# A change to a kernel

A Trainium2 kernel in raw Bass. Each change is traced through the code before it is run; then its result is given, and at the end why.

## The inputs

From the reference program:

~~~python
kernel_name = 'mk_macaron_d1_jaxref_r4_75b678'
_drawn_inputs = setup_inputs
def setup_inputs(seed: int=0):
    np.random.seed(seed)
    _w = jnp.asarray
    def _L0_attn_setup():
        import jax, jax.numpy as jnp
        import numpy as np
        D_MODEL = 256
        D_K = 256
        B = 4
        T = 512
        key = jax.random.key(seed)
        k_x, k_q, k_k, k_v = jax.random.split(key, 4)
        s = 1.0 / np.sqrt(D_MODEL)
        return {'x': jax.random.normal(k_x, (B, T, D_MODEL), dtype=jnp.float32), 'Wq': jax.random.normal(k_q, (D_MODEL, D_K), dtype=jnp.float32) * s, 'Wk': jax.random.normal(k_k, (D_MODEL, D_K), dtype=jnp.float32) * s, 'Wv': jax.random.normal(k_v, (D_MODEL, D_K), dtype=jnp.float32) * s}
    _L0_attn_in = _L0_attn_setup()
    def _L0_ffn_setup():
        import jax, jax.numpy as jnp
        import numpy as np
        BLOCK = 16
        _GRID = jnp.array([0.0, 0.5, 1.0, 1.5, 2.0, 3.0, 4.0, 6.0], dtype=jnp.float32)
        _MID = jnp.array([0.25, 0.75, 1.25, 1.75, 2.5, 3.5, 5.0], dtype=jnp.float32)
        def fp4_quant_dequant(x):
            shape = x.shape
            xb = x.reshape(shape[:-1] + (shape[-1] // BLOCK, BLOCK))
            scale = jnp.max(jnp.abs(xb), axis=-1, keepdims=True) / 6.0
            scale = jnp.maximum(scale, jnp.float32(1e-12))
            xn = xb / scale
            idx = jnp.searchsorted(_MID, jnp.abs(xn))
            q = _GRID[idx] * jnp.sign(xn) * scale
            return q.reshape(shape)
        def fp4_linear(x, w):
            xq = fp4_quant_dequant(x)
            wq = fp4_quant_dequant(w)
            return jnp.einsum('bsk,nk->bsn', xq, wq)
        key = jax.random.key(seed)
        k1, k2, k3, k4 = jax.random.split(key, 4)
        H, I = (256, 704)
        x = jax.random.normal(k1, (4, 1024, H), dtype=jnp.float32)
        w_gate = jax.random.normal(k2, (I, H), dtype=jnp.float32) * 0.02
        w_up = jax.random.normal(k3, (I, H), dtype=jnp.float32) * 0.02
        w_down = jax.random.normal(k4, (H, I), dtype=jnp.float32) * 0.02
        return {'x': x, 'w_gate': w_gate, 'w_up': w_up, 'w_down': w_down}
    _L0_ffn_in = _L0_ffn_setup()
    _d = {'L0_attn_x': _L0_attn_in['x'], 'L0_attn_Wq': _L0_attn_in['Wq'], 'L0_attn_Wk': _L0_attn_in['Wk'], 'L0_attn_Wv': _L0_attn_in['Wv'], 'L0_ffn_w_gate': _L0_ffn_in['w_gate'], 'L0_ffn_w_up': _L0_ffn_in['w_up'], 'L0_ffn_w_down': _L0_ffn_in['w_down']}
    _x0 = _d['L0_attn_x']
    _d['L0_attn_x'] = jax.random.normal(jax.random.fold_in(jax.random.key(seed), 1), (4, 2048, 256), dtype=_x0.dtype)
    del _x0
    return _d
def setup_inputs(seed=0):
    import zlib
    import numpy as np
    out = dict(_drawn_inputs(seed))
    spreads = {}
    factors = {}
    for name, (base, spread) in spreads.items():
        noise = np.random.default_rng([zlib.crc32(name.encode()), seed]).standard_normal(out[name].shape)
        drawn = base * np.exp(spread * noise) if base else spread * noise
        out[name] = jnp.asarray(drawn.astype(out[name].dtype))
    for name, factor in factors.items():
        out[name] = (out[name] * factor).astype(out[name].dtype)
    return out
~~~

## The kernel

This version passes the check below. Parts that the changes do not touch are left out, as marked.

~~~python
import concourse.bass as bass
from concourse import mybir
from contextlib import ExitStack
def macaron_block_kernel(nc, x_in, wq_in, wk_in, wv_in, wg_in, wu_in, wd_in, out):
    f32, f16, bf16, i32, i16 = (mybir.dt.float32, mybir.dt.float16, mybir.dt.bfloat16, mybir.dt.int32,
                                mybir.dt.int16)
    ALU, ACT, AX = mybir.AluOpType, mybir.ActivationFunctionType, mybir.AxisListType
    P = 128
    B, T, D = x_in.shape
    F = wg_in.shape[0]
    NT = B * T // P
    TB = T // P
    NP = NT // 2
    BL = 16
    XB, HB = D // BL, F // BL
    KT = D // P
    FT, FR = F // P, F % P
    RT = 2 * F // P
    GT = 4
# ... lines 20 to 22 left out
    SCALE_MIN = 1e-12
    SIXTH = 1.0 / 6.0
    Z_DOWN = D ** -0.5
    SPLIT9 = 2.0 ** 15 + 1.0
    CODE = 2.0 ** -14
# ... lines 28 to 31 left out
    X_UP, W_UP, Q_UP = 2.0 ** 10, 2.0 ** 13, 2.0 ** 3
# ... lines 33 to 35 left out
    Y_UP = 2.0 ** 6
    P_LN = 15.0 * 0.6931471805599453
    NEG = -3.0e38
    W_MIN, M_MIN = 2.0 ** -100, 2.0 ** -60
# ... lines 40 to 45 left out
    with ctx:
        def sb(name, shape, dt):
            return ctx.enter_context(nc.sbuf_tensor(name, shape, dt))
        def sem(name):
            return ctx.enter_context(nc.semaphore(name))
        x_sb = sb("x_sb", [P, NT * D], f32)
        wguT = sb("wguT", [P, 2, RT, KT, P], f16)
# ... lines 53 to 55 left out
        id16 = sb("id16", [P, P], f16)
        id32 = sb("id32", [P, P], f32)
        mask = sb("mask", [P, P], f32)
        cst = sb("cst", [P, 8], f32)
# ... lines 60 to 64 left out
        C_G, C_U, C_D, C_V, C_M = range(5)
# ... lines 66 to 68 left out
        def carve(cols, dt=f32):
            words = cols if dt in (f32, i32) else (cols + 1) // 2
            words += -words % 8
            v = arena[:, at[0]:at[0] + words]
            at[0] += words
            assert at[0] <= ARENA, at[0]
            return (v if dt == f32 else v.bitcast(dt))[:, 0:cols]
# ... lines 76 to 136 left out
        dn = carve(2 * F, i16)
        FW = F + FR
        dq16 = carve(2 * 2 * FW, f16).rearrange("p (l t f) -> p l t f", l=2, t=2)
        wq_raw, wk_raw, wv_raw = (carve(KT * D) for _ in range(3))
        wqT, wkT = (carve(KT * D) for _ in range(2))
        NB1, NB2 = RT * XB, 2 * HB
        wam, wsc, wri, wsp, wsd = (carve(NB1) for _ in range(5))
        wsh, wsl = (carve(NB1, f16) for _ in range(2))
        dam, dsc, dri, dsp, dsd = (carve(NB2) for _ in range(5))
        dsh, dsl = (carve(NB2, f16) for _ in range(2))
        am = carve(5)
        gam = carve(4)
        gpw = carve(4)
        gin = carve(4)
# ... lines 151 to 157 stand in the diff
        wy = carve(RT * D)
        ps = ctx.enter_context(nc.psum_tensor("ps", [P, 8, 512], f32))
        psf = ps.rearrange("p a c -> p (a c)")
        ps_gate, ps_up = ([psf[:, 1536 * u + F * k:1536 * u + F * (k + 1)] for u in range(2)] for k in range(2))
        GU_CUTS = (0, 512, 1024, 2 * F)
        ps_dn = [ps[:, 6 + u, 0:D] for u in range(2)]
        ps_m = ps[:, 7, :]
        ps_s = ps[:, 0:6, :].rearrange("p a c -> p (a c)")
        ps_o = ps[:, 6, 0:D]
        ps_a, ps_b = ps[:, 7, :], ps[:, 5, :]
# ... lines 168 to 175 stand in the diff
        w_tr, w_peak = sem("columns_transposed"), sem("column_maxima")
        d_qhi = sem("wd_q_hi")
        w_floor, w_pow, w_inv, w_cst = sem("w_floor"), sem("w_pow"), sem("w_inv"), sem("w_cst")
        w_s, w_rin, w_y, w_n, w_c, w_g, w_sp, w_sd, w_sh, w_sl, w_q = (
# ... lines 180 to 186 stand in the diff
        v_hi, m_floor = sem("wv_hi"), sem("m_floor")
        x_mean, x_sqs, x_ve, x_rstd, x_nr, x_z, x_amax, x_s, x_rin, x_sd, x_sh, x_sl, x_y, x_n, x_c, x_g, x_q = (
            sem("x_" + n) for n in ("mean", "squares", "var_eps", "rstd", "mean_rstd", "z", "amax", "scale", "rin", "sd",
                                    "shi", "slo", "y", "cells", "codes", "g", "q"))
        x_T = [sem(f"x_T{k}_landed") for k in range(2)]
        g_mm, u_mm = sem("gate_product"), sem("up_product")
# ... lines 193 to 196 left out
        h_T = [sem(f"h_T{k}_landed") for k in range(4)]
# ... lines 198 to 200 left out
        aux_mm, aux_hi, aux_lo = sem("aux_product"), sem("aux_hi"), sem("aux_lo")
        s_mm, s_mask, s_cmax, s_max, s_bias = (sem(n) for n in ("scores", "scores_masked", "chunk_max", "scores_max", "exp_bias"))
        p_exp, p_hi, p_lo = sem("exp_done"), sem("prob_hi"), sem("prob_lo")
        pT_hi, pT_lo = ({c: sem(f"prob_{n}_landed_{c}") for c in P_CAP} for n in ("hi", "lo"))
        z_T, pv = sem("z_T_landed"), sem("pv_product")
        o_rec, o_fac, o_add = sem("rowsum_inverse"), sem("out_factor"), sem("attention_added")
        keys_z, keys_v = sem("keys_z_copied"), sem("keys_v_copied")
# ... lines 208 to 224 stand in the diff
        X_SLOT = (7, 9, 11, 13)
        FIRST, END = LAG, TB + LAG
# ... lines 227 to 266 left out
        x_dram = x_in.rearrange("b (t p) d -> p (b t) d", p=P)
# ... lines 268 to 276 left out
        def sp_h_T(n, w):
# ... lines 278 to 280 left out
            nc.sync.dma_start_transpose(hT[w].rearrange("p (c r) -> p c r", r=P), hq[w % 2]).then_inc(h_T[w], 16)
        def sp_pair(gp, odd, first=False, x2=True, free=None):
            if not first:
                sp_h_T(gp * 2 - 1, (2 * odd - 1) % 4)
            if x2:
                sp_x_T(gp + 2, odd)
# ... lines 287 to 296 stand in the diff
                nc.sync.wait_ge(w_q, 2 * k + pl + 1)
                c0 = pl * RT * D
                nc.sync.dma_start_transpose(wguT[:, pl, t0:t1].rearrange("p t k c -> p (t k) c"),
                                            wq16[:, c0 + t0 * D:c0 + t1 * D]).then_inc(w_T[k], 16)
# ... lines 301 to 329 left out
        def sp_p_T(b, i, pl):
# ... lines 331 to 333 left out
                nc.sync.wait_ge(pv, before(b, i) + 1)
# ... lines 335 to 359 stand in the diff
                for pl, c0, c1, w in ((0, 0, FW, WD_HI), (1, 0, FW, WD_LO), (0, FR, F, WD_HI_SHIFTED)):
                    sp.dma_start_transpose(wdT[:, w:w + (c1 - c0) // P, t * P:(t + 1) * P], dq16[:, pl, t, c0:c1]
                                           ).then_inc(d_T, 16)
            sp_x_T(2, 0)
# ... lines 364 to 369 stand in the diff
                    sp_h_T(2 * k, 2 * k % 4)
# ... lines 371 to 461 left out
        def pool_pair(gp, odd, x3=True, x4=True, z1=False):
# ... lines 463 to 474 left out
        def _(pool):
# ... lines 476 to 486 left out
            for v in (id16[:], id32[:]):
                g.affine_select(out=v, in_=v, compare_op=ALU.not_equal, fill=1.0, base=0, pattern=[[-1, P]],
                                channel_multiplier=1)
# ... lines 490 to 495 stand in the diff
            pool_x_y(2)
# ... lines 497 to 524 left out
        def act_x_mean(q, p, par):
            if isinstance(q, int) and q >= 2:
                nc.scalar.wait_ge(x_nr, q - 1)
            for t in range(2):
                i = nc.scalar.activation(xjunk[t], x_sb[:, bass.ds((p * 2 + t) * D, D)], ACT.Copy, scale=-1.0 / D,
                                         accum_out=xnm[par][:, t:t + 1])
            i.then_inc(x_mean, 1)
        def act_x_squares(q, p, par):
# ... lines 533 to 537 left out
            for t in range(2):
                i = nc.scalar.activation(xjunk[2 + t], x_sb[:, bass.ds((p * 2 + t) * D, D)], ACT.Square,
                                         bias=xnm[par][:, t:t + 1], accum_out=xsq[par][:, t:t + 1])
            i.then_inc(x_sqs, 1)
        def act_x_z(q, p):
# ... lines 543 to 547 left out
            for t in range(2):
                i = nc.scalar.activation(xz[:, t * D:(t + 1) * D], x_sb[:, bass.ds((p * 2 + t) * D, D)], ACT.Identity,
                                         bias=col(xnr, t), scale=col(xr, t))
            i.then_inc(x_z, 1)
        def act_x_n(q):
            nc.scalar.wait_ge(x_y, q + 1)
            if not isinstance(q, int) or q >= 1:
                nc.scalar.wait_ge(x_c, q)
            nc.scalar.activation(xn, xy, ACT.Copy, scale=CELLS / (CODE * Z_DOWN), bias=-0.5).then_inc(x_n, 1)
        def act_silu(n, u):
            nc.scalar.wait_ge(g_mm, n + 1)
            if not isinstance(n, int) or n >= 2:
                nc.scalar.wait_ge(h_h, n - 1)
            nc.scalar.activation(sg[u], ps_gate[u], ACT.Silu,
                                 scale=cst[:, C_G:C_G + 1]).then_inc(h_silu, 1)
# ... lines 563 to 567 left out
        def act_h_c(n, u):
# ... lines 569 to 571 left out
            nc.scalar.activation(hc[u], hn[u], ACT.Copy, scale=0.25 * CODE, bias=0.125 * CODE).then_inc(h_c, 1)
        def act_h_fc(gp, odd):
# ... lines 574 to 576 left out
            nc.scalar.activation(hfc[odd], hpw, ACT.Identity, scale=cst[:, C_D:C_D + 1]).then_inc(h_fc, 1)
        def act_x_c(q):
# ... lines 579 to 586 stand in the diff
                act_h_n(a - 1, 1)
            if x4:
                act_x_mean(gp + 4, p + 4, odd)
# ... lines 590 to 616 left out
        def aux_src(u, bank=ps_a):
            return bank if u < KT else bank.rearrange("p (t d) -> p t d", d=D)
        def act_aux_hi(a, u, slot, par, bank=ps_a):
# ... lines 620 to 668 left out
        def _(act):
            def w_n_part(k):
                nt, r, _ = w_views(k)
                act.wait_ge(w_y, k + 1)
                nc.scalar.activation(wn[:, r].rearrange("p (t j b) -> p t j b", j=BL, b=XB),
                                     wy[:, r].rearrange("p (t b j) -> p t j b", j=BL, b=XB), ACT.Copy, scale=CELLS,
                                     bias=-0.5).then_inc(w_n, 1)
            def w_c_part(k):
                _, r, _ = w_views(k)
# ... lines 678 to 713 stand in the diff
                if first == ATTENTION:
                    act_attention(act)
                    continue
# ... lines 717 to 737 stand in the diff
                    if not first and k == NP - 3:
# ... lines 739 to 746 left out
        V = nc.vector
        def dve_x_amax(q):
            V.wait_ge(x_z, q + 1)
            V.tensor_reduce(xam.rearrange("p (t b) -> p t b", t=2), xz.rearrange("p (t b j) -> p t b j", t=2, j=BL),
                            axis=AX.X, op=ALU.max, apply_absolute_value=True).then_inc(x_amax, 1)
        def dve_x_s(q):
            V.wait_ge(x_amax, q + 1)
            V.tensor_scalar(xs, xam, X_S, SCALE_MIN / CODE, ALU.mult, ALU.max).then_inc(x_s, 1)
        def dve_x_rin(q):
            V.wait_ge(x_s, q + 1)
            V.reciprocal(xri, xs).then_inc(x_rin, 1)
        def dve_x_y(q):
            V.wait_ge(x_rin, q + 1)
            V.tensor_tensor(xy.rearrange("p (t j b) -> p t b j", t=2, j=BL),
                            xz.rearrange("p (t b j) -> p t b j", t=2, j=BL),
                            xri.rearrange("p (t b) -> p t b", t=2).unsqueeze(3).to_broadcast([P, 2, XB, BL]),
                            ALU.mult).then_inc(x_y, 1)
        def dve_x_sd(q):
            V.wait_ge(x_s, q + 1)
            V.scalar_tensor_tensor(xsd, xs, SPLIT9, xs, ALU.mult, ALU.subtract).then_inc(x_sd, 1)
        def dve_x_sh(q):
            V.wait_ge(x_sd, q + 1)
            V.scalar_tensor_tensor(xsh, xs, SPLIT9, xsd, ALU.mult, ALU.subtract).then_inc(x_sh, 1)
        def dve_x_sl(q):
            V.wait_ge(x_sh, q + 1)
            V.tensor_tensor(xsl, xs, xsh, ALU.subtract).then_inc(x_sl, 1)
        def dve_x_c(q):
            V.wait_ge(x_n, q + 1)
            V.tensor_scalar(xc, xn, 0.25 * CODE, 0.125 * CODE, ALU.mult, ALU.add).then_inc(x_c, 1)
        def dve_x_g(q):
            V.wait_ge(x_c, q + 1)
            V.tensor_scalar(xc.bitcast(i16), xc.bitcast(i16), ROUND_CODE, ROUND_CODE, ALU.add, ALU.subtract
                            ).then_inc(x_g, 1)
        def dve_x_q(q, pl, done=None):
# ... lines 781 to 791 left out
        def dve_h(n, u):
            V.wait_ge(u_mm, n + 1)
            V.wait_ge(h_silu, n + 1)
            if not isinstance(n, int) or n >= 2:
                V.wait_ge(h_y, n - 1)
            V.scalar_tensor_tensor(h[u], ps_up[u], cst[:, C_U:C_U + 1], sg[u], ALU.mult, ALU.mult).then_inc(h_h, 1)
# ... lines 798 to 801 left out
        def dve_h_s(n, u):
            V.wait_ge(h_amax, n + 1)
            V.tensor_scalar(hs[u], ham[u], SIXTH, SCALE_MIN, ALU.mult, ALU.max).then_inc(h_s, 1)
        def dve_h_rin(n, u):
            V.wait_ge(h_s, n + 1)
            V.reciprocal(hri[u], hs[u]).then_inc(h_rin, 1)
# ... lines 808 to 837 left out
        def dve_h_q(gp, u, landed):
# ... lines 839 to 842 left out
            V.tensor_tensor(hq[u].rearrange("p (l j b) -> p l j b", l=2, j=BL),
                            hc[u].rearrange("p (j b) -> p j b", j=BL).unsqueeze(1).to_broadcast([P, 2, BL, HB]),
                            hsp2.rearrange("p (l u b) -> p l u b", l=2, u=2)[:, :, u].unsqueeze(2
                            ).to_broadcast([P, 2, BL, HB]), ALU.mult).then_inc(h_q, 1)
        def dve_res(gp, odd, u, tile):
            V.wait_ge(d_mm, 2 * gp + u + 1)
            V.wait_ge(h_fc, gp + 1)
            xs_ = x_sb[:, bass.ds(tile * D, D)]
            V.scalar_tensor_tensor(xs_, ps_dn[u], hfc[odd][:, u:u + 1], xs_, ALU.mult, ALU.add).then_inc(res, 1)
        def dve_last_add(i):
# ... lines 853 to 859 stand in the diff
            if start is None:
                dve_res(gp - 2, odd, 0, p * 2 - 4)
# ... lines 862 to 923 left out
        def dve_aux_lo(a, u, slot, par, bank=ps_a):
# ... lines 925 to 987 left out
        def dve_attention(dve):
# ... lines 989 to 994 left out
            for s in range(FIRST, END - 2):
                dve_slot(B - 1, s, last=True)
# ... lines 997 to 1017 stand in the diff
                V.tensor_scalar(wn[:, r].bitcast(f16), wn[:, r], 0.25 * CODE, 0.125 * CODE, ALU.mult, ALU.add
                                ).then_inc(w_c, 1)
            def w_grid(k):
                _, r, _ = w_views(k)
                dve.wait_ge(w_c, k + 1)
                V.tensor_scalar(wn[:, r], wn[:, r], ROUND_CODE, ROUND_CODE, ALU.add, ALU.subtract).then_inc(w_g, 1)
            def w_q_part(k):
# ... lines 1025 to 1053 stand in the diff
            def d_planes(pl, sc, done):
                V.tensor_tensor(dq16[:, pl, :, 0:F].rearrange("p t (j b) -> p t j b", j=BL),
                                dn.bitcast(f16).rearrange("p (t j b) -> p t j b", t=2, j=BL),
                                sc.rearrange("p (t b) -> p t b", t=2).unsqueeze(2).to_broadcast([P, 2, BL, HB]),
                                ALU.mult).then_inc(done, 1)
# ... lines 1059 to 1156 stand in the diff
                V.tensor_scalar(wv_hi, wvr, gup[:, 3:4], None, ALU.mult).then_inc(v_hi, 1)
# ... lines 1158 to 1165 stand in the diff
                dve.wait_ge(m_pow, 1)
                V.tensor_scalar(min_.bitcast(i32), mpw.bitcast(i32), -1, INV_BITS, ALU.mult, ALU.add).then_inc(m_inv, 1)
                V.tensor_scalar(cst[:, C_M:C_M + 1], mpw, 1.0 / (X_UP * Y_UP) / D ** 0.5, None, ALU.mult)
# ... lines 1169 to 1176 left out
            for first in PHASES:
# ... lines 1178 to 1180 left out
                if first:
                    for i in (TB - 2, TB - 1):
                        dve.wait_ge(pT_hi[color(i)], landed(B - 1, i))
                        dve.wait_ge(pT_lo[color(i)], landed(B - 1, i))
                if first:
                    dve_h(2 * first, 0)
                    dve_h_amax(2 * first, 0)
# ... lines 1188 to 1199 stand in the diff
                for k in range(NP - 6, NP):
# ... lines 1201 to 1213 left out
                for j in range(3, 0, -1):
                    dve_res(first + NP - (j + 1) // 2, j <= 2, j % 2, NT - j)
                    if not first:
                        for u in {3: (0, 1), 2: (2, 3)}.get(j, ()):
# ... lines 1218 to 1242 stand in the diff
                if c == 2:
                    i.then_inc(u_mm, 1)
        def pe_pair(gp, qd, par, start=None):
            for u in range(2):
                n, k = 2 * gp + u, None if start is None else 2 * start + u
                pe_gate_up(gp, qd, par, u, k)
                if k == 4:
                    if gp < NP:
                        nc.tensor.wait_ge(d_T, 96)
                        nc.tensor.wait_ge(m_floor, 1)
                    else:
                        nc.tensor.wait_ge(o_add, NT + 1)
# ... lines 1255 to 1261 stand in the diff
            steps = [(kt, xl, wl) for kt in range(KT) for xl, wl in ((0, 0), (0, 1), (1, 0))]
            for s, (kt, xl, wl) in enumerate(steps):
                i = nc.tensor.matmul(psf[:, 1536 * u + lo:1536 * u + hi], xv[:, u, xl, kt, :], wguT[:, wl, lo // P:hi // P, kt, :],
# ... lines 1265 to 1343 left out
        def pe_attention(pe):
# ... lines 1345 to 1349 left out
            for s in range(FIRST, END):
# ... lines 1351 to 1355 left out
                if s == END - 2:
                    pe_gate_up(NP + 1, NP // 2, 1, 1, 3)
# ... lines 1358 to 1366 stand in the diff
                nc.tensor.matmul(peak_all(r), ones[0:1, :], peak[r][0:1, 0:PEAKS[r][0]], start=True, stop=True
# ... lines 1368 to 1373 stand in the diff
                    for k in range(KT):
# ... lines 1375 to 1400 stand in the diff
                    pe_pair(i * 2 + (first + 4), i + (first // 2 + 2), 0)
# ... lines 1402 to 1409 left out
                if not first:
                    pe_aux(1, 1, NS - 1, ps_a0[1])
# ... lines 1412 to 1418 stand in the diff
_INS = ["L0_attn_x", "L0_attn_Wq", "L0_attn_Wk", "L0_attn_Wv", "L0_ffn_w_gate", "L0_ffn_w_up", "L0_ffn_w_down"]
# ... lines 1420 to 1434 left out
~~~

## The check

Each version is built for the chip and then run in the instruction-level simulator with its race detector on. The run must end, and the outputs must be finite and agree with the reference within bounds. A version can fail by a data race, a semaphore race, a deadlock, NaN or inf, wrong values, a read of memory that it has not written, or a refusal by the build. The simulator fills memory that was never written with NaN and refuses most reads of bytes that still belong to an earlier tile. The race detector takes semaphore waits and drains, with what follows from them, as order. Queue order serves between TensorE's matmuls and transposes, except in the row-tile case below; on another engine it does not order a compute instruction's write after an earlier compute instruction's read, whatever the distance. It also counts as data races, when nothing orders them, two engines on one PSUM bank and 32-partition quadrant, reads included; two matmuls from different row tiles of one tiling mode into one bank and quadrant; and two Pool instructions in which different Q7 cores both read or both write the same 16 partitions, the cores being counted from each operand's start partition. A wait on an engine's compute instruction covers its earlier compute instructions. Most reads of SBUF or PSUM bytes last written under another tensor's name are refused, padding included.

## Change 1, to the kernel above

~~~diff
--- before.py
+++ after.py
@@ -151,7 +151,7 @@
         gup = carve(4)
         mam, mgm, mpw, min_, mup = (carve(1) for _ in range(5))
         ones = carve(P)
-        peak = [carve(2) for _ in range(3)]
+        peak = [carve(2) for _ in range(4)]
         assert at[0] <= keys_end
         at[0] = keys_end
         w_raw = carve(RT * D)
@@ -168,8 +168,8 @@
         ps_a0 = [ps[:, k, :] for k in (1, 2, 4, 5)]
         ld_gate, ld_mid, ld_up, ld_down, ld_q, ld_k, ld_v = (
             sem(f"loaded_{n}") for n in ("gate", "gate_and_up", "up", "down", "q", "k", "v"))
-        X_PARTS = [(0, GT), (GT, TB)] + [(b * TB, (b + 1) * TB) for b in range(1, B)]
-        ld_x = [sem(f"loaded_x{k}") for k in range(len(X_PARTS))]
+        ld_gate_b = sem("loaded_gate_second_part")
+        ld_x = [sem(f"loaded_x{k}") for k in range(4)]
         consts_made = sem("consts_made")
         id_zeroed = sem("id_zeroed")
         w_amax, w_col, w_gmax = sem("w_amax"), sem("w_col"), sem("w_gmax")
@@ -180,7 +180,7 @@
             sem("w_" + n) for n in ("scale", "rin", "y", "cells", "codes", "g", "sp", "sd", "shi", "slo", "q"))
         d_amax, d_s, d_rin, d_y, d_n, d_c, d_g, d_sp, d_sd, d_sh, d_sl, d_q = (
             sem("wd_" + n) for n in ("amax", "scale", "rin", "y", "cells", "codes", "g", "sp", "sd", "shi", "slo", "q"))
-        w_T, d_T = [sem(f"w_T{k}_landed") for k in range(2)], sem("wd_T_landed")
+        w_T, d_T = [sem(f"w_T{k}_landed") for k in range(3)], sem("wd_T_landed")
         qk_tr, qk_ev, m_done, m_amax, m_pow, m_inv, m_up, m_hi, m_lo = (
             sem("m_" + n) for n in ("qk_transposed", "qk_evacuated", "product", "amax", "pow", "inv", "up",
                                     "hi", "lo"))
@@ -208,17 +208,17 @@
         stored = sem("stored")
         def blocks(v, tiles, n):
             return v.rearrange("p (t j b) -> p t b j", t=tiles, j=BL)
-        W_PIECES = ((0, FT), (FT, RT))
+        W_PIECES = ((0, 4), (4, 8), (8, RT))
         def w_views(k):
             t0, t1 = W_PIECES[k]
             a, b, c0, c1 = t0 * D, t1 * D, t0 * XB, t1 * XB
             return t1 - t0, slice(a, b), slice(c0, c1)
-        PEAKS = ((2, 4, 3), (2, 6, 2), (1, 6, 1))
-        def peak_row(r):
-            n, bank, columns = PEAKS[r]
-            return ps[0:1, bank, 0:columns * P]
+        PEAKS = ((1, 4, 2, slice(0, P + FR)), (1, 3, 2, slice(FR, 2 * P)), (2, 6, 2, slice(0, 2 * P)),
+                 (1, 6, 1, slice(0, P)))
+        def peak_row(r, columns):
+            return ps[0:1, PEAKS[r][1], columns]
         def peak_all(r):
-            n, bank, columns = PEAKS[r]
+            n, bank, columns, _ = PEAKS[r]
             return ps[:, bank, columns * P:columns * P + n]
         def col(v, c, rows=P):
             return v[0:rows, c:c + 1]
@@ -287,10 +287,9 @@
             if free is not None:
                 nc.sync.wait_ge(pv, free)
             sp_h_T(gp * 2, 2 * odd)
-        def sp_load_x(eng, k):
-            t0, t1 = X_PARTS[k]
-            eng.dma_start(x_sb[:, t0 * D:t1 * D].rearrange("p (t d) -> p t d", d=D),
-                          x_dram[:, t0:t1, :]).then_inc(ld_x[k], 16)
+        def load_x(eng, p):
+            eng.dma_start(x_sb[:, p * 2 * D:(p + 1) * 2 * D].rearrange("p (t d) -> p t d", d=D),
+                          x_dram[:, p * 2:(p + 1) * 2, :]).then_inc(ld_x[p if p < 2 else 2 + p % 2], 16)
         def sp_w_T(k):
             t0, t1 = W_PIECES[k]
             for pl in range(2):
@@ -335,25 +334,32 @@
             nc.sync.dma_start_transpose(pT[c][pl][:, 0:i + 1, :], pq[i % 2][pl][:, 0:w]).then_inc((pT_hi, pT_lo)[pl][c], 16)
         wr = w_raw.rearrange("p (t k) -> p t k", k=D)
         G1 = FT * P
-        def sp_load_gate(eng):
-            eng.dma_start(wr[:, 0:FT, :], wg_in[0:G1, :].rearrange("(t p) k -> p t k", p=P)).then_inc(ld_gate, 16)
-            eng.dma_start(wr[0:FR, FT, :], wg_in[G1:F, :]).then_inc(ld_mid, 16)
-        def act_load_up(eng):
-            eng.dma_start(wr[:, FT + 1:RT, :], wu_in[P - FR:F, :].rearrange("(t p) k -> p t k", p=P)).then_inc(ld_up, 16)
-            eng.dma_start(wr[FR:P, FT, :], wu_in[0:P - FR, :]).then_inc(ld_mid, 16)
+        def sp_load_gate(sp):
+            for t0, t1, ld in ((0, 3, ld_gate), (3, FT, ld_gate_b)):
+                sp.dma_start(wr[:, t0:t1, :], wg_in[t0 * P:t1 * P, :].rearrange("(t p) k -> p t k", p=P)).then_inc(ld, 16)
+            sp.dma_start(wr[0:FR, FT, :], wg_in[G1:F, :]).then_inc(ld_mid, 16)
+        def act_load_up(act):
+            act.dma_start(wr[FR:P, FT, :], wu_in[0:P - FR, :]).then_inc(ld_mid, 16)
+            act.dma_start(wr[:, FT + 1:RT, :], wu_in[P - FR:F, :].rearrange("(t p) k -> p t k", p=P)).then_inc(ld_up, 16)
         @block.sync
         def _(sp):
             sp_load_gate(sp)
-            sp_load_x(sp, 0)
+            for dst, src, ld in ((wq_raw, wq_in, ld_q), (wk_raw, wk_in, ld_k)):
+                sp.dma_start(dst.rearrange("p (t k) -> p t k", t=KT),
+                             src.rearrange("(t p) k -> p t k", p=P)).then_inc(ld, 16)
             sp.dma_start(d_raw.rearrange("p (t k) -> p t k", t=2),
                          wd_in.rearrange("(t p) k -> p t k", p=P)).then_inc(ld_down, 16)
-            for dst, src, ld in ((wq_raw, wq_in, ld_q), (wk_raw, wk_in, ld_k), (wv_raw, wv_in, ld_v)):
-                sp.dma_start(dst.rearrange("p (t k) -> p t k", t=KT),
-                             src.rearrange("(t p) k -> p t k", p=P)).then_inc(ld, 16)
+            sp.dma_start(wv_raw.rearrange("p (t k) -> p t k", t=KT),
+                         wv_in.rearrange("(t p) k -> p t k", p=P)).then_inc(ld_v, 16)
+            load_x(sp, 2)
+            load_x(sp, 3)
             sp_w_T(0)
             sp_x_T(0, 0)
             sp_w_T(1)
+            sp_w_T(2)
             sp_x_T(1, 1)
+            load_x(sp, 4)
+            load_x(sp, 5)
             sp.wait_ge(d_qhi, 2)
             sp.wait_ge(d_q, 2)
             for t in range(2):
@@ -364,6 +370,8 @@
             for k in range(NP):
                 if k < NP - 2:
                     sp_pair(k, k % 2, first=(k == 0), x2=(k > 0))
+                    if k + 6 < NP:
+                        load_x(sp, k + 6)
                 else:
                     sp_h_T(2 * k - 1, (2 * k - 1) % 4)
                     sp_z_T(k - (NP - 2))
@@ -490,6 +498,7 @@
             g.affine_select(out=mask[:], in_=mask[:], compare_op=ALU.is_ge, fill=NEG, base=0, pattern=[[-1, P]],
                             channel_multiplier=1).then_inc(consts_made, 1)
             pool_x_rstd(0, 0)
+            pool_x_y(0)
             pool_x_rstd(1, 1)
             pool_x_y(1)
             pool_x_rstd(2, 0)
@@ -579,8 +588,10 @@
             nc.scalar.wait_ge(x_n, q + 1)
             nc.scalar.wait_ge(x_q, q)
             nc.scalar.activation(xc, xn, ACT.Copy, scale=0.25 * CODE, bias=0.125 * CODE).then_inc(x_c, 1)
-        def act_pair(gp, p, odd, start=None, x2=True, x3=True, x4=True, z1=False):
+        def act_pair(gp, p, odd, start=None, x2=True, x3=True, x4=True, z1=False, loaded=None):
             a = 2 * gp
+            if loaded is not None:
+                nc.scalar.wait_ge(ld_x[2 + odd], loaded)
             if not (isinstance(gp, int) and gp == 0):
                 act_silu(a, 0)
             if start != 0:
@@ -678,36 +689,44 @@
                 act.wait_ge(w_n, k + 1)
                 nc.scalar.activation(wn[:, r].bitcast(f16), wn[:, r], ACT.Copy, scale=0.25 * CODE, bias=0.125 * CODE
                                      ).then_inc(w_c, 1)
+            load_x(act, 0)
             act_load_up(act)
+            load_x(act, 1)
             act.wait_ge(consts_made, 1)
             act_load_table(ACT.Silu)
             act.wait_ge(ld_x[0], 16)
             act_x_mean(0, 0, 0)
             act_x_squares(0, 0, 0)
-            sp_load_x(act, 1)
             act_x_z(0, 0)
             w_n_part(0)
-            sp_load_x(act, 2)
-            w_n_part(1)
+            act.wait_ge(ld_x[1], 16)
+            act_x_mean(1, 1, 1)
+            act_x_squares(1, 1, 1)
             act_x_n(0)
+            act_x_c(0)
             for e, dst in enumerate((wqT, wkT)):
                 act.wait_ge(qk_tr, e + 1)
                 nc.scalar.activation(dst, ps[:, 5 + e, :], ACT.Copy).then_inc(qk_ev, 1)
+            act_x_z(1, 1)
+            w_n_part(1)
             act.wait_ge(w_c, 1)
             w_c_part(1)
-            act_x_mean(1, 1, 1)
-            act_x_squares(1, 1, 1)
-            act_x_z(1, 1)
-            act.wait_ge(ld_x[1], 16)
+            w_n_part(2)
+            w_c_part(2)
+            act_x_n(1)
+            act.wait_ge(ld_x[2], 16)
             act_x_mean(2, 2, 0)
+            act_x_c(1)
             act_x_squares(2, 2, 0)
-            act_x_n(1)
             act_x_z(2, 2)
+            act_silu(0, 0)
             act.wait_ge(d_y, 1)
             nc.scalar.activation(dn.rearrange("p (t j b) -> p t j b", t=2, j=BL),
                                  dy.rearrange("p (t b j) -> p t j b", t=2, j=BL), ACT.Copy, scale=CELLS, bias=-0.5
                                  ).then_inc(d_n, 1)
-            act_silu(0, 0)
+            act.wait_ge(d_n, 1)
+            nc.scalar.activation(dn.bitcast(f16), dn, ACT.Copy, scale=0.25 * CODE, bias=0.125 * CODE).then_inc(d_c, 1)
+            act.wait_ge(ld_x[3], 16)
             act_x_mean(3, 3, 1)
             act_x_squares(3, 3, 1)
             for first in PHASES:
@@ -717,21 +736,11 @@
                 if first:
                     act_load_table(ACT.Silu)
                     act.wait_ge(p_lo, NT)
-                act_pair(first, 0, 0, start=0)
-                act_pair(first + 1, 1, 1, start=1)
-                if first:
-                    with act.Fori(0, (NP - 6) // 2) as i:
-                        act_pair(i * 2 + (first + 2), i * 2 + 2, 0)
-                        act_pair(i * 2 + (first + 3), i * 2 + 3, 1)
-                else:
-                    for part in range(2, len(X_PARTS)):
-                        p0, p1 = 2 if part == 2 else TB // 2 * (part - 1) - 4, TB // 2 * part - 4
-                        if part + 1 < len(X_PARTS):
-                            sp_load_x(act, part + 1)
-                        act.wait_ge(ld_x[part], 16)
-                        with act.Fori(0, (p1 - p0) // 2) as i:
-                            act_pair(i * 2 + p0, i * 2 + p0, 0)
-                            act_pair(i * 2 + (p0 + 1), i * 2 + (p0 + 1), 1)
+                act_pair(first, 0, 0, start=0, loaded=None if first else 32)
+                act_pair(first + 1, 1, 1, start=1, loaded=None if first else 32)
+                with act.Fori(0, (NP - 6) // 2) as i:
+                    act_pair(i * 2 + (first + 2), i * 2 + 2, 0, loaded=None if first else i * 16 + 48)
+                    act_pair(i * 2 + (first + 3), i * 2 + 3, 1, loaded=None if first else i * 16 + 48)
                 for k in range(NP - 4, NP):
                     act_pair(first + k, k, k % 2, x2=(k < NP - 2), x3=(k < NP - 3), x4=(k < NP - 4),
                              z1=(not first and k == NP - 1))
@@ -853,7 +862,8 @@
             dve_attention_add((B - 1) * TB + i, i, ((B - 1) * TB + i) * D)
         def dve_pair(gp, qd, p, odd, start=None, x2=True, x3=True, end=False, adds=False):
             a = 2 * gp
-            dve_h_rin(a, 0)
+            if start != 0 or gp != 0:
+                dve_h_rin(a, 0)
             if x2:
                 dve_x_sh(gp + 2)
             dve_h(a + 1, 1)
@@ -997,21 +1007,43 @@
         @block.vector
         def _(dve):
             dve.wait_ge(id_zeroed, 1)
-            def w_amax_part(k):
-                _, r, c = w_views(k)
-                V.tensor_reduce(wam[:, c], w_raw[:, r].rearrange("p (b j) -> p b j", j=BL), axis=AX.X, op=ALU.max,
-                                apply_absolute_value=True).then_inc(w_amax, 1)
+            def w_amax_part(t0, t1):
+                V.tensor_reduce(wam[:, t0 * XB:t1 * XB], w_raw[:, t0 * D:t1 * D].rearrange("p (b j) -> p b j", j=BL),
+                                axis=AX.X, op=ALU.max, apply_absolute_value=True).then_inc(w_amax, 1)
+            PARTS = (slice(0, W_PIECES[0][1] * XB), slice(W_PIECES[0][1] * XB, NB1))
+            SCALED = (slice(0, (FT + 1) * XB), slice((FT + 1) * XB, NB1))
+            def w_scale(n):
+                c = SCALED[n]
+                dve.wait_ge(w_amax, (2, 3)[n])
+                V.tensor_scalar(wsc[:, c], wam[:, c], SIXTH, SCALE_MIN, ALU.mult, ALU.max).then_inc(w_s, 1)
+            def w_rinv(n):
+                c = SCALED[n]
+                dve.wait_ge(w_s, n + 1)
+                V.reciprocal(wri[:, c], wsc[:, c]).then_inc(w_rin, 1)
+            def w_diff(n):
+                c = PARTS[n]
+                dve.wait_ge(w_sp, (1, 5)[n])
+                V.scalar_tensor_tensor(wsd[:, c], wsp[:, c], SPLIT9, wsp[:, c], ALU.mult, ALU.subtract).then_inc(w_sd, 1)
+            def w_hi(n):
+                c = PARTS[n]
+                dve.wait_ge(w_sd, n + 1)
+                V.scalar_tensor_tensor(wsh[:, c], wsp[:, c], SPLIT9, wsd[:, c], ALU.mult, ALU.subtract).then_inc(w_sh, 1)
+            def w_lo(n):
+                c = PARTS[n]
+                dve.wait_ge(w_sh, n + 1)
+                V.tensor_tensor(wsl[:, c], wsp[:, c], wsh[:, c], ALU.subtract).then_inc(w_sl, 1)
             def w_y_part(k):
                 _, r, c = w_views(k)
                 nb = c.stop - c.start
+                dve.wait_ge(w_rin, 1 if k == 0 else 2)
                 V.tensor_tensor(wy[:, r].rearrange("p (b j) -> p b j", j=BL),
                                 w_raw[:, r].rearrange("p (b j) -> p b j", j=BL),
                                 wri[:, c].unsqueeze(2).to_broadcast([P, nb, BL]), ALU.mult).then_inc(w_y, 1)
             def find_peaks(r):
-                n = PEAKS[r][0]
-                dve.wait_ge(w_tr, (3, 5, 6)[r])
-                V.tensor_reduce(peak[r][0:1, 0:n], peak_row(r).rearrange("p (n c) -> p n c", n=n), axis=AX.X, op=ALU.max
-                                ).then_inc(w_peak, 1)
+                n, _, _, columns = PEAKS[r]
+                dve.wait_ge(w_tr, (2, 4, 6, 7)[r])
+                V.tensor_reduce(peak[r][0:1, 0:n], peak_row(r, columns).rearrange("p (n c) -> p n c", n=n), axis=AX.X,
+                                op=ALU.max).then_inc(w_peak, 1)
             def w_code(k):
                 _, r, _ = w_views(k)
                 dve.wait_ge(w_n, k + 1)
@@ -1025,29 +1057,37 @@
                 nt, r, c = w_views(k)
                 dve.wait_ge(w_g, k + 1)
                 for pl, sc, done in ((0, wsh, w_sh), (1, wsl, w_sl)):
-                    dve.wait_ge(done, 1)
+                    dve.wait_ge(done, 1 if k == 0 else 2)
                     c0 = pl * RT * D
                     V.tensor_tensor(
                         wq16[:, c0 + r.start:c0 + r.stop].rearrange("p (t j b) -> p t j b", j=BL, b=XB),
                         wn[:, r].bitcast(f16).rearrange("p (t j b) -> p t j b", j=BL, b=XB),
                         sc[:, c].rearrange("p (t b) -> p t b", b=XB).unsqueeze(2).to_broadcast([P, nt, BL, XB]),
                         ALU.mult).then_inc(w_q, 1)
-            def w_norm(m):
-                c = slice(2 * m, 2 * m + 2)
+            def norm_columns(m):
+                return (slice(0, 1), slice(1, 2), slice(2, 4))[m]
+            def norm_floor(m):
                 dve.wait_ge(w_gmax, m + 1)
-                V.tensor_scalar(gam[:, c], peak_all(m), W_MIN, None, ALU.max).then_inc(w_floor, 1)
+                V.tensor_scalar(gam[:, norm_columns(m)], peak_all(m), W_MIN, None, ALU.max).then_inc(w_floor, 1)
+            def norm_pow(m):
+                c = norm_columns(m)
                 dve.wait_ge(w_floor, m + 1)
                 V.tensor_scalar(gpw[:, c].bitcast(i32), gam[:, c].bitcast(i32), EXP_BITS, None, ALU.bitwise_and
                                 ).then_inc(w_pow, 1)
+            def norm_inv(m):
+                c = norm_columns(m)
                 dve.wait_ge(w_pow, m + 1)
                 V.tensor_scalar(gin[:, c].bitcast(i32), gpw[:, c].bitcast(i32), -1, INV_BITS, ALU.mult, ALU.add
                                 ).then_inc(w_inv, 1)
-                for k, f in (((C_G, 1.0 / Q_UP), (C_U, 1.0 / Q_UP)), ((C_D, 0.5 / Q_UP), (C_V, 1.0 / Y_UP)))[m]:
-                    V.tensor_scalar(cst[:, k:k + 1], gpw[:, k:k + 1], f, None, ALU.mult)
+            def norm_factors(m):
+                c = norm_columns(m)
                 dve.wait_ge(w_inv, m + 1)
-                for k in (2 * m, 2 * m + 1):
+                for k in range(c.start, c.stop):
                     i = V.tensor_scalar(gup[:, k:k + 1], gin[:, k:k + 1], W_UP if k == 3 else Q_UP / CODE, None, ALU.mult)
                 i.then_inc(w_cst, 1)
+                for k, f in (((C_G, 1.0 / Q_UP),), ((C_U, 1.0 / Q_UP),), ((C_D, 0.5 / Q_UP), (C_V, 1.0 / Y_UP)))[m]:
+                    V.tensor_scalar(cst[:, k:k + 1], gpw[:, k:k + 1], f, None, ALU.mult)
+            def normed(m):
                 dve.wait_ge(w_cst, m + 1)
             def column_peak(k, v):
                 V.tensor_reduce(am[:, k:k + 1], v, axis=AX.X, op=ALU.max, apply_absolute_value=True).then_inc(w_col, 1)
@@ -1059,98 +1099,116 @@
                 dve.wait_ge(done, 1)
                 V.tensor_copy(dq16[:, pl, :, F:FW], dq16[:, pl, :, 0:FR]).then_inc(done, 1)
             gt = FT * XB
+            a_end = W_PIECES[0][1] * XB
             dve.wait_ge(ld_gate, 16)
-            w_amax_part(0)
-            dve.wait_ge(w_amax, 1)
+            w_amax_part(0, 3)
+            dve.wait_ge(ld_gate_b, 16)
+            dve.wait_ge(ld_mid, 32)
+            w_amax_part(3, FT + 1)
+            dve.wait_ge(w_amax, 2)
+            w_scale(0)
             column_peak(0, wam[:, 0:gt])
-            dve.wait_ge(ld_mid, 32)
-            dve.wait_ge(ld_up, 16)
-            w_amax_part(1)
-            dve.wait_ge(w_amax, 2)
             column_peak(1, wam[:, gt:gt + XB])
-            column_peak(2, wam[:, gt + XB:NB1])
-            V.tensor_scalar(wsc, wam, SIXTH, SCALE_MIN, ALU.mult, ALU.max).then_inc(w_s, 1)
-            dve.wait_ge(w_s, 1)
-            V.reciprocal(wri, wsc).then_inc(w_rin, 1)
-            dve.wait_ge(w_rin, 1)
+            w_rinv(0)
             w_y_part(0)
+            dve_x_amax(0)
             find_peaks(0)
-            dve_x_amax(0)
             dve_x_s(0)
             dve_x_rin(0)
-            w_y_part(1)
-            w_norm(0)
-            dve_x_y(0)
-            for n, (r, c, k) in enumerate(((slice(0, P), slice(0, gt), 0), (slice(0, FR), slice(gt, gt + XB), 0),
-                                           (slice(FR, P), slice(gt, gt + XB), 1), (slice(0, P), slice(gt + XB, NB1), 1))):
-                V.tensor_scalar(wsp[r, c], wsc[r, c], gup[r, k:k + 1], None, ALU.mult).then_inc(w_sp, 1)
-            dve.wait_ge(w_sp, 4)
-            V.scalar_tensor_tensor(wsd, wsp, SPLIT9, wsp, ALU.mult, ALU.subtract).then_inc(w_sd, 1)
+            dve.wait_ge(ld_up, 16)
+            w_amax_part(FT + 1, RT)
+            norm_floor(0)
+            dve.wait_ge(w_amax, 3)
+            column_peak(2, wam[:, gt + XB:NB1])
+            norm_pow(0)
+            w_scale(1)
+            norm_inv(0)
             w_code(0)
-            dve.wait_ge(w_sd, 1)
-            V.scalar_tensor_tensor(wsh, wsp, SPLIT9, wsd, ALU.mult, ALU.subtract).then_inc(w_sh, 1)
+            norm_factors(0)
+            normed(0)
+            V.tensor_scalar(wsp[:, 0:a_end], wsc[:, 0:a_end], gup[:, 0:1], None, ALU.mult).then_inc(w_sp, 1)
+            dve_x_sd(0)
+            w_diff(0)
             w_grid(0)
-            dve.wait_ge(w_sh, 1)
-            V.tensor_tensor(wsl, wsp, wsh, ALU.subtract).then_inc(w_sl, 1)
-            dve_x_sd(0)
+            w_hi(0)
+            dve_x_sh(0)
+            w_lo(0)
+            dve_x_sl(0)
             w_q_part(0)
-            dve_x_sh(0)
-            dve_x_c(0)
-            dve_x_sl(0)
             dve_x_g(0)
+            w_rinv(1)
             dve_x_q(0, 0)
             dve_x_q(0, 1)
+            find_peaks(1)
+            w_y_part(1)
+            norm_floor(1)
+            w_y_part(2)
+            norm_pow(1)
+            dve_x_amax(1)
+            norm_inv(1)
+            dve_x_s(1)
+            norm_factors(1)
+            dve_x_rin(1)
+            normed(1)
+            for r, c, k in ((slice(0, P), slice(a_end, gt), 0), (slice(0, FR), slice(gt, gt + XB), 0),
+                            (slice(FR, P), slice(gt, gt + XB), 1), (slice(0, P), slice(gt + XB, NB1), 1)):
+                V.tensor_scalar(wsp[r, c], wsc[r, c], gup[r, k:k + 1], None, ALU.mult).then_inc(w_sp, 1)
             w_grid(1)
+            w_diff(1)
+            dve_x_sd(1)
+            w_hi(1)
+            dve_x_sh(1)
+            w_lo(1)
+            dve_x_sl(1)
             w_q_part(1)
-            dve_x_amax(1)
-            dve_x_s(1)
+            w_grid(2)
+            w_q_part(2)
             dve.wait_ge(ld_v, 16)
             column_peak(4, wv_raw)
-            dve_x_rin(1)
+            dve_x_g(1)
+            dve_x_q(1, 0, (0, 0))
+            dve_x_q(1, 1)
             dve.wait_ge(ld_down, 16)
             V.tensor_reduce(dam, d_raw.rearrange("p (b j) -> p b j", j=BL), axis=AX.X, op=ALU.max,
                             apply_absolute_value=True).then_inc(d_amax, 1)
+            dve.wait_ge(m_done, 1)
+            V.tensor_reduce(mam, ps_m, axis=AX.X, op=ALU.max, apply_absolute_value=True).then_inc(m_amax, 1)
             dve.wait_ge(d_amax, 1)
+            V.tensor_scalar(dsc, dam, SIXTH, SCALE_MIN, ALU.mult, ALU.max).then_inc(d_s, 1)
             column_peak(3, dam)
-            V.tensor_scalar(dsc, dam, SIXTH, SCALE_MIN, ALU.mult, ALU.max).then_inc(d_s, 1)
             dve.wait_ge(d_s, 1)
             V.reciprocal(dri, dsc).then_inc(d_rin, 1)
-            dve_x_sd(1)
+            dve_x_amax(2)
+            dve_x_s(2)
             dve.wait_ge(d_rin, 1)
             V.tensor_tensor(dy.rearrange("p (b j) -> p b j", j=BL), d_raw.rearrange("p (b j) -> p b j", j=BL),
                             dri.unsqueeze(2).to_broadcast([P, NB2, BL]), ALU.mult).then_inc(d_y, 1)
-            dve_x_sh(1)
-            dve_x_c(1)
-            dve_x_sl(1)
-            dve_x_g(1)
-            dve_x_q(1, 0, (0, 0))
-            dve_x_q(1, 1)
-            find_peaks(1)
-            dve_x_amax(2)
-            dve_x_s(2)
             dve_x_rin(2)
+            find_peaks(2)
+            dve_h(0, 0)
+            norm_floor(2)
             dve_x_sd(2)
-            dve_h(0, 0)
+            norm_pow(2)
             dve_h_amax(0, 0)
-            w_norm(1)
+            norm_inv(2)
+            dve_h_s(0, 0)
+            norm_factors(2)
+            dve_h_rin(0, 0)
+            normed(2)
             V.tensor_scalar(dsp, dsc, gup[:, 2:3], None, ALU.mult).then_inc(d_sp, 1)
-            dve.wait_ge(d_n, 1)
-            V.tensor_scalar(dn.bitcast(f16), dn, 0.25 * CODE, 0.125 * CODE, ALU.mult, ALU.add).then_inc(d_c, 1)
             dve.wait_ge(d_sp, 1)
             V.scalar_tensor_tensor(dsd, dsp, SPLIT9, dsp, ALU.mult, ALU.subtract).then_inc(d_sd, 1)
+            dve.wait_ge(d_sd, 1)
+            V.scalar_tensor_tensor(dsh, dsp, SPLIT9, dsd, ALU.mult, ALU.subtract).then_inc(d_sh, 1)
             dve.wait_ge(d_c, 1)
             V.tensor_scalar(dn, dn, ROUND_CODE, ROUND_CODE, ALU.add, ALU.subtract).then_inc(d_g, 1)
-            dve.wait_ge(d_sd, 1)
-            V.scalar_tensor_tensor(dsh, dsp, SPLIT9, dsd, ALU.mult, ALU.subtract).then_inc(d_sh, 1)
-            dve_h_s(0, 0)
             dve.wait_ge(d_sh, 1)
             V.tensor_tensor(dsl, dsp, dsh, ALU.subtract).then_inc(d_sl, 1)
             dve.wait_ge(d_g, 1)
             d_planes(0, dsh, d_qhi)
             dve.wait_ge(d_sl, 1)
             d_planes(1, dsl, d_q)
-            dve.wait_ge(m_done, 1)
-            V.tensor_reduce(mam, ps_m, axis=AX.X, op=ALU.max, apply_absolute_value=True).then_inc(m_amax, 1)
+            find_peaks(3)
             def wv_planes():
                 wv_hi, wv_lo = (wv_sb[:, :, l, :] for l in range(2))
                 wvr = wv_raw.rearrange("p (t k) -> p t k", t=KT)
@@ -1158,8 +1216,8 @@
                 dve.wait_ge(v_hi, 1)
                 V.scalar_tensor_tensor(wv_lo, wvr, gup[:, 3:4], wv_hi, ALU.mult, ALU.subtract).then_inc(v_hi, 1)
             def m_scale():
-                dve.wait_ge(w_gmax, 3)
-                V.tensor_scalar(mgm, peak_all(2), M_MIN, None, ALU.max).then_inc(m_floor, 1)
+                dve.wait_ge(w_gmax, 4)
+                V.tensor_scalar(mgm, peak_all(3), M_MIN, None, ALU.max).then_inc(m_floor, 1)
             def m_planes():
                 dve.wait_ge(m_floor, 1)
                 V.tensor_scalar(mpw.bitcast(i32), mgm.bitcast(i32), EXP_BITS, None, ALU.bitwise_and).then_inc(m_pow, 1)
@@ -1188,12 +1246,11 @@
                     dve_h_s(2 * first, 0)
                 dve_pair(first, first // 2, 0, 0, start=0)
                 if not first:
-                    find_peaks(2)
-                    wv_planes()
                     m_scale()
+                    m_planes()
                 dve_pair(first + 1, first // 2, 1, 1, start=1, adds=(first > 0))
                 if not first:
-                    m_planes()
+                    wv_planes()
                 with dve.Fori(0, (NP - 8) // 4) as i:
                     for j in range(4):
                         dve_pair(i * 4 + (first + 2 + j), i * 2 + (first // 2 + 1 + j // 2), i * 4 + (2 + j), j % 2)
@@ -1218,25 +1275,27 @@
                             dve_aux_lo(u, u, NS - 1, 0, ps_a0[u])
                         if j == 2:
                             dve_z_stats(2, 2 * GT * D)
-        def pe_down(n, qd, w):
+        def pe_idle_products(bank, count):
+            for _ in range(count):
+                nc.tensor.matmul(bank, id16[:], wguT[:, 0, 0, :, :].rearrange("p k c -> p (k c)"), start=True, stop=True)
+        def pe_down(n, qd, w, fill=0):
             qd, w = quad(qd, w)
-            nc.tensor.wait_ge(h_T[w], qd * 16 + 16)
             if not isinstance(n, int) or n >= 2:
                 nc.tensor.wait_ge(res, n - 1)
+            pe_idle_products(ps_dn[w % 2], fill)
+            nc.tensor.wait_ge(h_T[w], qd * 16 + 16)
             for s, (c, k) in enumerate(DOWN_STEPS):
                 i = nc.tensor.matmul(ps_dn[w % 2], hT[w][:, c * P:(c + 1) * P], wdT[:, k, :], start=(s == 0),
                                      stop=(s == len(DOWN_STEPS) - 1))
             i.then_inc(d_mm, 1)
-        def pe_gate_up(gp, qd, par, u, k, between=None):
+        def pe_gate_up(gp, qd, par, u, k):
             if u == 0:
                 nc.tensor.wait_ge(x_T[par], qd * 16 + 16)
             if k is None or k >= 2:
                 nc.tensor.wait_ge(h_h, 2 * gp + u - 1)
             for c in range(len(GU_CUTS) - 1):
-                if k == 0 and c == 1:
-                    if between is not None:
-                        between()
-                    nc.tensor.wait_ge(w_T[1], 32)
+                if k == 0 and c >= 1:
+                    nc.tensor.wait_ge(w_T[c], 32)
                 i = gate_up(par, u, c)
                 if c == 1:
                     i.then_inc(g_mm, 1)
@@ -1255,7 +1314,7 @@
                 if k == 5 and gp < NP:
                     nc.tensor.wait_ge(m_lo, 1)
                 if k is None or k >= 4:
-                    pe_down(n - 4, qd, 2 * par + u - 4)
+                    pe_down(n - 4, qd, 2 * par + u - 4, fill=0)
         def gate_up(par, u, c):
             lo, hi = GU_CUTS[c:c + 2]
             xv = xT[par].rearrange("p (t l k c) -> p t l k c", t=2, l=2, k=KT)
@@ -1358,9 +1417,9 @@
         @block.tensor
         def _(pe):
             def column_peaks(r):
-                for n, (k, ready) in enumerate((((0, 1), (1, 2), (2, 3)), ((3, 5), (4, 5)), ((None, 1),))[r]):
-                    pe.wait_ge(w_col if r < 2 else m_amax, ready)
-                    nc.tensor.transpose(peak_row(r)[:, n * P:(n + 1) * P], mam if r == 2 else am[:, k:k + 1], id32[:]
+                for n, (k, ready) in enumerate((((0, 1), (1, 2)), ((1, 2), (2, 3)), ((3, 5), (4, 5)), ((None, 1),))[r]):
+                    pe.wait_ge(m_amax if r == 3 else w_col, ready)
+                    nc.tensor.transpose(peak_row(r, slice(n * P, (n + 1) * P)), mam if r == 3 else am[:, k:k + 1], id32[:]
                                         ).then_inc(w_tr, 1)
             def peaks_to_all(r):
                 pe.wait_ge(w_peak, r + 1)
@@ -1368,6 +1427,8 @@
                                  ).then_inc(w_gmax, 1)
             pe.wait_ge(consts_made, 1)
             column_peaks(0)
+            peaks_to_all(0)
+            column_peaks(1)
             for e, (src, ld) in enumerate(((wq_raw, ld_q), (wk_raw, ld_k))):
                 pe.wait_ge(ld, 16)
                 for it in range(KT):
@@ -1375,26 +1436,28 @@
                         i = nc.tensor.transpose(ps[:, 5 + e, k * D + it * P:k * D + (it + 1) * P],
                                                 src[:, it * D + k * P:it * D + (k + 1) * P], id32[:])
                 i.then_inc(qk_tr, 1)
-            peaks_to_all(0)
             pe.wait_ge(qk_ev, 2)
             for it in range(KT):
                 for k in range(KT):
                     i = nc.tensor.matmul(ps_m[:, it * D:(it + 1) * D], wqT[:, k * D + it * P:k * D + (it + 1) * P],
                                          wkT[:, k * D:(k + 1) * D], start=(k == 0), stop=(k == KT - 1))
             i.then_inc(m_done, 1)
+            peaks_to_all(1)
             pe.wait_ge(w_T[0], 32)
             for first in PHASES:
                 if first == ATTENTION:
                     pe_attention(pe)
                     continue
                 if not first:
-                    pe_gate_up(0, 0, 0, 0, 0, between=lambda: column_peaks(1))
-                    peaks_to_all(1)
+                    pe_gate_up(0, 0, 0, 0, 0)
+                    column_peaks(2)
+                    peaks_to_all(2)
                     pe_gate_up(0, 0, 0, 1, 1)
-                    column_peaks(2)
+                    column_peaks(3)
                     pe_gate_up(1, 0, 1, 0, 2)
+                    peaks_to_all(3)
                     pe_gate_up(1, 0, 1, 1, 3)
-                    peaks_to_all(2)
+                    pe_idle_products(ps_dn[0], 24)
                 for k in range(2, 4):
                     pe_pair(first + k, (first + k) // 2, k % 2, start=k)
                 with pe.Fori(0, (NP - 8) // 2) as i:
@@ -1412,7 +1475,7 @@
                     pe.wait_ge(h_h, NT)
                     pe_aux(2, 2, NS - 1, ps_a0[2])
                 pe_down(n - 3, n // 4 - 1, 1)
-                pe_down(n - 2, n // 4 - 1, 2)
+                pe_down(n - 2, n // 4 - 1, 2, fill=0 if first else 28)
                 if not first:
                     pe_aux(3, 3, NS - 1, ps_a0[3])
                 pe_down(n - 1, n // 4 - 1, 3)
~~~

### Trace

1. The diff in order.
 - `peak` grows from 3 to 4 pieces.
 - `ld_x` becomes four semaphores; `ld_gate_b` is new.
 - `w_T` has three entries and `W_PIECES` is (0,4),(4,8),(8,RT).
 - `PEAKS` becomes rounds in banks 4, 3, 6, 6.
 - `load_x` replaces `sp_load_x`. SP loads pairs 2, 3, 4, 5 and then k+6; ACT loads pairs 0 and 1.
 - Pool adds `pool_x_y(0)`; ACT adds `act_x_c(0)`, `act_x_c(1)`, `d_c` and per-pair `loaded` waits.
 - DVE is resequenced. `w_norm` is split into floor, pow, inv and factors, and the `m_amax` reduce moves ahead of the down-weight work.
 - `m_scale` and `m_planes` now come before `wv_planes`.
 - PE gains `pe_idle_products`, waits on `w_T[c]`, and reorders its peak rounds.

2. Weight pieces. F=704, so FT=5, FR=64, RT=11. Cuts (0,512,1024,1408) match pieces 0:4, 4:8 and 8:11. In `pe_gate_up` with k=0, c=1 waits `w_T[1]` 32 and c=2 waits `w_T[2]` 32. Each semaphore gets two transposes of 16, so each wait needs both. `w_T[0]` is awaited before the phase. This closes.

3. Weight scales. `w_sp` reaches 1 after the first write and 5 after the four later ones; `w_diff` waits (1, 5). `w_amax` waits are 2 and 3 of three reduces. SCALED[0] is 0:96, from tiles 0 to 5, and PARTS[0] is 0:64, inside it. `w_y_part(1)` takes tiles 4 to 7 and waits `w_rin` 2. Both ranges are covered before use.

4. Peak rounds 0 and 1. Round 0 transposes into bank 4, columns 0:128 and 128:256. `find_peaks(0)` waits `w_tr` 2 and reads 0:192, which is tiles 0 to 4 plus the 64 gate rows of tile 5. Round 1 uses bank 3 and reads 64:256. `norm_floor(0)` reads bank 4 while `column_peaks(1)` writes bank 3, so the banks differ. `gate_up` with u=1 later writes banks 3 to 5, but `w_T[1]` depends on `w_q` of piece 1, which follows `normed(1)`. Both rounds close.

5. x load counts. NT=64 and NP=32. ACT's pair gp needs pair gp+4: 32 for gp 0 and 1, then i*16+48. At i=0 this is 48, the third load of that parity; at i=12 it is 240, the fifteenth (pair 30 or 31). SP's last load is k=25, pair 31. The counts agree.

6. Can different loads meet one of these waits? Load 4 shares `ld_x[2]` with load 2. It is issued after `sp_x_T(1, 1)`, and x_q of pair 1 needs `act_x_c(1)`, which follows ACT's wait `ld_x[2]` 16. That order holds if `sp_x_T` waits for x_q, whose lines are left out. Load 5 shares `ld_x[3]` with load 3. ACT's `act.wait_ge(ld_x[3], 16)` stands after `d_y`, which DVE makes after `dve_x_q(1, 1)`. Nothing printed puts this wait, or load 3's landing, before load 5. The Trainium skill's DMA page says completion is not FIFO per issuing engine, and that increments of two DMAs in flight on one semaphore can fill each other's count. This place stays open as a possible semaphore race.

7. Round 2, bank 6. PE transposes am columns 3 and 4 into columns 0:256, then `peaks_to_all(2)` writes `peak_all(2)` at column 256 and raises `w_gmax` to 3. DVE reads it in `norm_floor(2)`: `V.tensor_scalar(gam[...], peak_all(m), W_MIN, ...)`. PE goes on to `pe_gate_up(0, 0, 0, 1, 1)`, which with k=1 has no `h_h` wait and no `w_T` wait. Then comes `column_peaks(3)`.

8. What holds `column_peaks(3)` behind the read in step 7? Its only wait is `pe.wait_ge(m_amax, 1)`. Before the change DVE produced `m_amax` after `w_norm(1)`, so that wait also covered the bank 6 read. Now the `mam` reduce stands before `d_s`, well ahead of `find_peaks(2)`, `dve_h(0, 0)` and `norm_floor(2)`. The wait is already met. The transpose writes row 0 of bank 6, columns 0:128, while DVE may read all partitions of bank 6 at column 256. Quadrant 0 is shared. The bytes differ, but the skill's PSUM page counts by bank and quadrant, so different columns do not help. `w_floor` is never awaited by PE in the printed lines. The suspicion stands: this pair is unordered.

9. Round 3 and the idle products. `peaks_to_all(3)` writes `peak_all(3)`, bank 6 column 128. DVE reads it in `m_scale`, placed after `dve_pair(first, ..., start=0)`, and then raises `m_floor`. PE continues with `pe_gate_up(1, 0, 1, 1, 3)`, which waits `h_h` >= 2. That comes from `dve_h(a + 1, 1)` inside pair 0, before `m_scale`. Next is `pe_idle_products(ps_dn[0], 24)`, 24 matmuls into bank 6 columns 0:256, column 128 included.

10. Does the `m_floor` wait cover step 9? It stands in `pe_pair` under `if k == 4`, reached only after the idle products. So matmuls overwrite the very word that `m_scale` reads, with no order between them. This second hazard is on the same bytes as well as the same bank.

11. Idle operands. `id16` is [128,128] f16 and `wguT[:, 0, 0, :, :]` is 256 f16 columns, landed under `w_T[0]` 32. The output is 256 fp32 words, half a bank. These are legal and written. The later fill of 28 into `ps_dn[0]` comes after the `res` wait in `pe_down`, so the previous tile has been read.

12. Other moves. `d_c` on ACT waits `d_n`, and DVE's grid step waits `d_c`. `find_peaks(3)` waits `w_tr` 7, the total 2+2+2+1. `peak` grows by one small piece. `m_planes` before `wv_planes` reads `mpw` and `min_`, made just before. No cycle appears: `peaks_to_all(3)` needs `w_peak` 4, from DVE before pair 0, and DVE's `u_mm` needs there are met by the earlier gate/up products.

13. Weighing. Steps 8 and 9 show two PE writes to bank 6 with no order against DVE reads, on lines fully printed, and they hold for every schedule the detector considers. The shared `ld_x[3]` of step 6 comes earlier in time and is the main rival, as a semaphore race. The forecast is a data race on PSUM bank 6.

Verdict before the run: it fails with a data race (chance of passing: 6 in 100).

### Result

The version failed with a data race.

~~~text
PsumBankConflict: PSUM bank conflict (core 0): DVE READ(ps) and the earlier PE WRITE(ps) both use PSUM bank 6, partitions 0-31, and nothing orders them: the earlier instruction is PE instruction #58 and engine DVE is only synchronized with PE instructions through #39.
Prior Instruction I-7180 :  PE Matmult wait:S[m_amax]>=1 out=[dt.float32@ps_set+3072:[[4096, 1], [1, 128]]] in=[dt.float32@id32_set:[[128, 128], [1, 128]], dt.float32@arena_set+17272:[[30336, 128], [1, 1]]] start_tensor_calc=True stop_tensor_calc=True is_transpose=True tile_size=(128, 32) tile_position=(0, 0)  update:S[columns_transposed]++1
Current Instruction I-3468 : DVE TensorScalarPtr wait:S[w_gmax]>=3 out=[dt.float32@arena_set+17242:[[30336, 128], [1, 2]]] in=[dt.float32@ps_set+3328:[[4096, 128], [1, 2]], 0.0000000000000000000000000000007888609052210118] op0=AluOpType.max reverse0=False op1=AluOpType.bypass reverse1=False apply_transpose=False is_tensor_scalar_addr=False is_scalar_tensor_tensor=False is_tensor_tensor_scan=False negate_second_output=False  update:S[w_floor]++1
~~~

## Trying a fix

Step 8 found it: I-7180, released by `m_amax`, writes bank 6 while I-3468, waiting `w_gmax` 3, reads it. PE must await `w_floor` 3. Step 10's `m_scale` read needs `m_floor` before the idle products; step 6's load 5 needs load 3 landed.

~~~diff
--- before.py
+++ after.py
@@ -360,4 +360,5 @@
             sp_x_T(1, 1)
             load_x(sp, 4)
+            sp.wait_ge(ld_x[3], 16)
             load_x(sp, 5)
             sp.wait_ge(d_qhi, 2)
@@ -1454,8 +1455,10 @@
                     peaks_to_all(2)
                     pe_gate_up(0, 0, 0, 1, 1)
+                    nc.tensor.wait_ge(w_floor, 3)
                     column_peaks(3)
                     pe_gate_up(1, 0, 1, 0, 2)
                     peaks_to_all(3)
                     pe_gate_up(1, 0, 1, 1, 3)
+                    nc.tensor.wait_ge(m_floor, 1)
                     pe_idle_products(ps_dn[0], 24)
                 for k in range(2, 4):
~~~

Each bank 6 write now follows the DVE read, and load 5 follows the increments that ACT's wait counts. Deadlock is the new risk: `norm_floor(2)` needs only products issued before `column_peaks(3)`, and `m_scale` likely only the four before the idle products. Load 3 is issued earlier on SP. Left-out Pool and ACT lines around `pool_x_y(0)` and the moved `act_x_c` could still hide a second race. Chance of passing: 77 in 100.

The patched version passed the check.

The run confirms the patch as a whole: `w_floor` 3 cures the reported pair. It was not run on a chip. No run tested the other two waits alone, so "needs load 3 landed" is not proven: left-out lines may already supply that order, and `sp.wait_ge(ld_x[3], 16)` may be more than needed. All 24 idle products stay, now behind the `m_scale` read of column 128, which they overwrite.

## Why change 1 failed

The rule is in the check's text and on the Trainium skill's PSUM page: two engines on one bank and 32-partition quadrant need an order, even at different columns. Before the change the `mam` reduce came after `w_norm(1)`, so PE's wait on `m_amax` also covered the bank 6 read.

A chip would be exposed too: the skill page gives `PSUM_COLLISION` and wrong read data when such accesses overlap in time. Whether they overlap in a given run is not shown.

The trace in hindsight. The forecast was right, and step 8 decided it. Steps 9 and 10 name a second conflict on bank 6 that the message does not reach; the patched version orders it with the `m_floor` wait, though no run showed it by itself.

Step 6 rested on the left-out body of `sp_x_T` and left `ld_x[3]` open. The patched version adds an SP wait there, so its pass does not tell whether the arrangement in the change was a race. Step 1 is wrong in a detail: the `mam` reduce does not move ahead of all the down-weight work, since the `dam` reduce still stands before it.

To carry over. When a producer is moved earlier on its engine, list every access, read or write, that its semaphore used to cover for the waiting engine. For PSUM, compare those with the waiting engine's later accesses, reads included, by bank and 32-partition quadrant, not by column.
